# A change to a kernel

A Trainium2 kernel in raw Bass. Each change is traced through the code before it is run; then its result is given, and at the end why.

## The inputs

From the reference program:

~~~python
kernel_name = 'mk_xattn_seq_d2_seqx_r8_f318a0'
~~~

The reference program's inputs, by name, type and shape:

~~~text
x: float32 [64, 64, 128]
ctx_1024: float32 [64, 64, 128]
mask_BxS2_ik0: int32 [64, 64]
L0_xattn_w_qkv: float32 [128, 384]
L0_xattn_b_qkv: float32 [384]
L0_xattn_w_ckv: float32 [128, 256]
L0_xattn_b_ckv: float32 [256]
L0_xattn_g1: float32 [128]
L0_xattn_be1: float32 [128]
L0_xattn_g2: float32 [128]
L0_xattn_be2: float32 [128]
L0_xattn_gf: float32 [128]
L0_xattn_bf: float32 [128]
L0_xattn_w1: float32 [128, 512]
L0_xattn_b1: float32 [512]
L0_xattn_w2: float32 [512, 128]
L0_xattn_b2: float32 [128]
L1_xattn_ln_w: float32 [128]
L1_xattn_ln_b: float32 [128]
L1_xattn_wq: float32 [128, 128]
L1_xattn_bq: float32 [128]
L1_xattn_wk: float32 [128, 128]
L1_xattn_bk: float32 [128]
L1_xattn_wv: float32 [128, 128]
L1_xattn_bv: float32 [128]
L1_xattn_wo: float32 [128, 128]
L1_xattn_bo: float32 [128]
~~~

## The kernel

This version passes the check below. Parts that the changes do not touch are left out, as marked.

~~~python
from collections import namedtuple
from contextlib import ExitStack
import concourse.bass as bass
from concourse import mybir
ALU = mybir.AluOpType
ACT = mybir.ActivationFunctionType
AX_X = mybir.AxisListType.X
F32 = mybir.dt.float32
F16 = mybir.dt.float16
BF16 = mybir.dt.bfloat16
I32 = mybir.dt.int32
P = 128
B, T, D = 64, 64, 128
H, DH, F = 16, 8, 512
CB = 8
CHUNKS = B // CB
TOK = CB * T
TILES = TOK // P
FC = F // P
G = 4
HG = H // G
PARTS = 2
TERMS = 3
# ... lines 24 to 26 left out
PAIRS = H // 2
VW = 16
TOPS = 32
# ... lines 30 to 32 left out
N_VEC = 12 + FC
KEYMASK = 32768.0
FILL = 16 * TERMS * G
Body = namedtuple("Body", "reg base")
FIRST, LAST = -1, CHUNKS
SLOTS = 12
STARTS = ((FIRST, 8), (0, 8), (LAST, 4))
LAG = {"in": -1, "ffn": 0, "out": 1}
def after(i, n=1):
    return Body(i.reg, i.base + n)
def chunk(stage, i):
    return i.base - LAG[stage] + (0 if i.reg is None else i.reg)
def odd(stage, i):
    return (i.base - LAG[stage]) % 2
def runs(stage, i):
    return i.reg is not None or 0 <= i.base - LAG[stage] < CHUNKS
def unit_stage(t):
    return "ffn" if t < 5 else "out" if t < 9 else "in"
# ... lines 51 to 54 left out
def ahead(i, t, n):
    for _ in range(n):
        i, t = (after(i), 0) if t == SLOTS - 1 else (i, t + 1)
# ... lines 58 to 84 stand in the diff
POOLED = [("keep", "ffn"), ("mask_row", "ffn"), ("gain", "ffn"), ("offset", "ffn"), ("x1_b2", "ffn"),
          ("x2_bo", "ffn")]
SIDES = []
for _t in range(SLOTS):
    if _t in NAT:
# ... lines 90 to 102 stand in the diff
        whole = sum(happens(n, s, a) for a in range(FIRST, b) for n, s in events if who in (None, READER.get(n)))
        part = [e for e in events[:names.index(name) + 1] if who in (None, READER.get(e[0]))]
        return whole + sum(happens(n, s, b) for n, s in part if b >= FIRST)
    n = upto(i.base)
    if i.reg is None:
        return n
    period = len([e for e in events if who in (None, READER.get(e[0]))])
    assert n > 0 and upto(i.base + 1) - n == period
    return i.reg * period + n
def some(count):
    return not isinstance(count, int) or count > 0
# ... lines 114 to 121 left out
C_IDB, C_EQ, C_HK, C_HQ = 0, P, 2 * P, 2 * P + T
# ... lines 123 to 144 left out
def xattn_program(nc, io, consts, out):
    ctx = ExitStack()
    with ctx:
        def sb(name, shape, dt=F32):
            return ctx.enter_context(nc.sbuf_tensor(name, shape, dt))
        def two(name, shape, dt=F32):
            return [sb(f"{name}{n}", shape, dt) for n in (0, 1)]
        def sem(name):
            return ctx.enter_context(nc.semaphore(name))
# ... lines 154 to 156 left out
        w2 = sb("w2", [P, FC, D])
        w_t = sb("w_t", [P, 4, D])
        vectors = sb("vectors", [N_VEC, P])
        cols = sb("cols", [P, N_VEC])
        (G1, BE1, GF, BF, LW, LB, BQ0, BK0, BKC, BQ1, BK1, BV1) = range(12)
# ... lines 162 to 173 left out
        identity_b = cstb[:, C_IDB:C_IDB + P]
# ... lines 175 to 179 left out
        normed_t = sb("normed_t", [P, TOK])
        normed_f = sb("normed_f", [P, TILES, D])
        normed_ft = sb("normed_ft", [P, TOK])
        ctx_t = two("ctx_t", [P, TOK])
        q_part = sb("q_part", [P, PARTS, TOK], F16)
        q_diag = sb("q_diag", [P, PARTS, CB, HG, T], F16)
        k_part = sb("k_part", [P, PARTS, CB, 2, T], F16)
        k1_part = sb("k1_part", [P, PARTS, TOK], F16)
        q_stack = two("q_stack", [P, G, CB, HG * T], F16)
        k_stack = two("k_stack", [P, G, CB, 2 * T], F16)
        q1_stack = sb("q1_stack", [P, G, CB, HG * T], F16)
        k1_stack = sb("k1_stack", [P, G, TOK], F16)
# ... lines 192 to 199 stand in the diff
        var_eps = {n: sb(f"var_eps_{n}", [P, TILES]) for n, _ in NORMS}
        rstd = {n: sb(f"rstd_{n}", [P, TILES]) for n, _ in NORMS}
        o_t = sb("o_t", [P, 4, 2, T])
        rden = sb("rden", [P, 32])
        o_nat = sb("o_nat", [P, 2, D])
        x1 = two("x1", [P, TILES, D])
        x2 = two("x2", [P, TILES, D])
        hidden = sb("hidden", [P, FC, TOK])
        k1_full = sb("k1_full", [P, TOK])
        mix_t = sb("mix_t", [P, TOK])
        mask_in = sb("mask_in", [P, TOK], I32)
        keep = sb("keep", [P, TOK])
        mask_row = two("mask_row", [P, TOK], F16)
        result = sb("result", [P, TILES, D])
        w_nat = k1_full
# ... lines 215 to 221 stand in the diff
        s_cols_read = sem("s_cols_read")
        s_wt = sem("s_wt")
        s_wt_read = sem("s_wt_read")
        s_setup = sem("s_setup")
        s_cast = sem("s_cast")
        s_x = sem("s_x")
        s_ctx = sem("s_ctx")
        s_mask = sem("s_mask")
        s_taken = sem("s_taken")
        s_var = sem("s_var")
        s_rstd = sem("s_rstd")
        s_norm = sem("s_norm")
        s_job = sem("s_job")
        s_act_job = sem("s_act_job")
        s_dve_job = sem("s_dve_job")
        s_hi = sem("s_hi")
        s_diag = sem("s_diag")
        s_k1_lo = sem("s_k1_lo")
        s_kst = sem("s_kst")
        s_qst = sem("s_qst")
        s_k1st = sem("s_k1st")
        s_q1st = sem("s_q1st")
# ... lines 244 to 249 stand in the diff
        s_o_t = sem("s_o_t")
        s_side = sem("s_side")
        s_side_read = sem("s_side_read")
        s_x1 = sem("s_x1")
        s_stored = sem("s_stored")
        s_step = sem("s_step")
        tokens = lambda a: a.rearrange("(c t b) q d -> c (b q) t d", c=CHUNKS, b=2)
# ... lines 257 to 288 left out
        def _(sp):
            def fill(stack, part, order, filled, terms=range(TERMS)):
                for t in terms:
                    for g in range(G):
                        rows = slice(HG * DH * g, HG * DH * (g + 1))
                        sp.dma_start(stack[HG * DH * t:HG * DH * (t + 1), g], part[rows, order[t]]).then_inc(filled, 16)
            def body(i):
                diag = q_diag[:].rearrange("p a b h q -> p a b (h q)")
                if runs("in", i):
                    c = chunk("in", i)
                    n_before = nth(RESIDUALS, after(i, -1), 5)
                    if some(n_before):
                        sp.wait_ge(s_x1, n_before)
                    sp.dma_start(x_in[odd("in", i)][:], x_d[c]).then_inc(s_x, 16)
                    if i.base != FIRST:
                        sp.wait_ge(s_act_job, nth(JOBS, after(i, -1), "ctx_t", "act"))
                    sp.dma_start(ctx_in[:], ctx_d[c]).then_inc(s_ctx, 16)
                if i.base == FIRST:
                    for dst, src in first_loads:
                        sp.dma_start(dst, src).then_inc(s_const, 16)
                if runs("ffn", i):
                    n_before = nth(POOLED, after(i, -1), "mask_row")
                    if some(n_before):
# ... lines 312 to 318 stand in the diff
                if runs("in", i):
                    sp.wait_ge(s_dve_job, nth(JOBS, i, "k0", "dve"))
                    fill(k_stack[odd("in", i)], k_part[:].rearrange("p a b s k -> p a b (s k)"), K_PART, s_kst)
                    sp.wait_ge(s_diag, nth(DIAGS, i, "q0_hi"))
                    fill(q_stack[odd("in", i)], diag, Q_PART, s_qst, (0, 1))
                    sp.wait_ge(s_diag, nth(DIAGS, i, "q0"))
                    fill(q_stack[odd("in", i)], diag, Q_PART, s_qst, (2,))
                if runs("ffn", i):
                    sp.wait_ge(s_k1_lo, chunk("ffn", i) + 1)
                    fill(k1_stack, k1_part, K_PART, s_k1st)
                    sp.dma_start(k1_stack[ROWS:ROWS + 1], mask_row[odd("ffn", i)][ROWS:ROWS + 1].unsqueeze(1).broadcast_to(
                        [1, G, TOK])).then_inc(s_k1st, 16)
                if runs("out", i):
                    sp.wait_ge(s_dve_job, nth(JOBS, i, "out", "dve"))
                    sp.dma_start(out_d[chunk("out", i)], result[:]).then_inc(s_stored, 16)
            pipeline(sp, body)
            sp.wait_ge(s_stored, 16 * (CHUNKS + 1))
# ... lines 336 to 342 stand in the diff
            def set_up():
                nc.gpsimd.memset(keep[:], 0.0).then_inc(s_stored, 16)
# ... lines 345 to 353 left out
            def body(i):
                if i.base == FIRST:
                    for dst, src in late_loads:
                        nc.gpsimd.dma_start(dst, src).then_inc(s_late, 16)
# ... lines 358 to 364 stand in the diff
                    pool.wait_ge(s_late, N_LATE)
                if runs("ffn", i):
                    o = odd("ffn", i)
                    nc.gpsimd.tensor_scalar(keep[:], mask_in[:], 0, 0, ALU.is_equal, ALU.is_equal).then_inc(s_pool, 1)
                    nc.gpsimd.tensor_scalar(mask_row[o][:], mask_in[:], 0, -KEYMASK, ALU.is_equal,
                                            ALU.mult).then_inc(s_pool, 1)
                    root(i, "x1")
                    pool.wait_ge(s_norm, nth(NORMS, i, "x1"))
                    nc.gpsimd.tensor_tensor(normed_f[:], normed_f[:], rows(row_g2), ALU.mult).then_inc(s_pool, 1)
                    pool.wait_ge(s_pool, nth(POOLED, i, "gain"))
                    nc.gpsimd.tensor_tensor(normed_f[:], normed_f[:], rows(row_be2), ALU.add).then_inc(s_pool, 1)
                    root(i, "x1_again")
                    nc.gpsimd.tensor_tensor(x1[o][:], x1[o][:], rows(row_b2), ALU.add).then_inc(s_pool, 1)
                    root(i, "x2")
# ... lines 379 to 385 stand in the diff
                act.wait_ge(s_job, nth(JOBS, i, name))
                return dense_bank[BANK[name]]
            def exp(i, t):
                act.wait_ge(s_scores_k, nth(UNITS, i, t))
                for n in (0, 1):
                    ins = nc.scalar.activation(
# ... lines 392 to 397 stand in the diff
                    act.wait_ge(s_side, nth(SIDES, i, ("nat", t)))
                half_of = (t + 1) % 2
                if layer(t) == 0:
                    dst = o_t[:, :, half_of, :].rearrange("p (s a) q -> p a s q", s=2)
                    src = mixed[:, 0:256].rearrange("p (a s q) -> p a s q", a=2, s=2)
                else:
                    dst = o_t[:, :, half_of, :]
                    src = mixed[:, 0:256].rearrange("p (g q) -> p g q", g=G)
                nc.scalar.copy(dst, src).then_inc(s_o_t, 1)
# ... lines 407 to 413 stand in the diff
                    side[:, 0:2 * P].rearrange("p (s t q) -> p s t q", s=2, t=2), ACT.Identity,
                    bias=cols[:, BV1:BV1 + 1]).then_inc(s_side_read, 1)
            def high(i, name, dst, src, bias):
                nc.scalar.activation(dst, src, ACT.Identity, bias=cols[:, bias:bias + 1]).then_inc(s_hi, 1)
            def keys(name, i):
                return job(i, name)[:].rearrange("p (b k) -> p b k", k=T)
            def scaled(i, name, dst, gain, offset):
# ... lines 421 to 470 stand in the diff
                        mix(i, t)
                    dense(i, t, "a")
                    dense(i, t, "b")
                    if unit:
                        copy_mixed(i, t)
                    if (i.base, t) == (FIRST, 11):
                        act.wait_ge(s_wt, 1)
                        nc.scalar.copy(w_t[:].rearrange("p w n -> p (w n)"), dense_bank[1][:]).then_inc(s_wt_read, 1)
            act.wait_ge(s_cols, 1)
            nc.scalar.copy(cols[:], query_bank[1][:, 0:N_VEC]).then_inc(s_cols_read, 1)
            act.wait_ge(s_cols_read, 1)
            act.wait_ge(s_setup, N_FILLS)
            pipeline(act, body)
        @block.tensor
        def _(pe):
# ... lines 486 to 489 left out
            def open_job(i, name):
                before, other = job_before(i, name)
                if before.base >= FIRST:
                    who = READER[other]
                    pe.wait_ge(s_act_job if who == "act" else s_dve_job, nth(JOBS, before, other, who))
                return dense_bank[BANK[name]]
            def transposes(i, name, src):
# ... lines 497 to 499 left out
                ins.then_inc(s_job, 1)
            def product(i, name, w, src):
                b = open_job(i, name)
                nc.tensor.matmul(b[:], w, src[:], start=True, stop=True).then_inc(s_job, 1)
            def by_tokens(i, name, src_t, w):
                b = open_job(i, name)
                for n in range(TILES):
                    ins = nc.tensor.matmul(b[:, n * D:(n + 1) * D], src_t[:, n * P:(n + 1) * P], w, start=True,
                                           stop=True)
# ... lines 509 to 541 stand in the diff
                if (t, where) == (8, "b") and runs("ffn", i):
# ... lines 543 to 566 stand in the diff
                    pe.wait_ge(s_kst if t == 9 else s_k1st, (FILL if t == 9 else FILL + 16) * (c + 1))
                    pe.wait_ge(s_qst if t == 9 else s_q1st, FILL * (c + 1))
                for n in (0, 1):
                    n_before = 2 * (nth(UNITS, i, t) - 1) - 1 + n
                    if some(n_before):
                        pe.wait_ge(s_taken, n_before)
                    if layer(t) == 0:
                        nc.tensor.matmul(
                            query_bank[n][:].rearrange("p (a k) -> p a k", a=4)[:, :, 0:T], eye_query,
                            hide_key.unsqueeze(1).broadcast_to([P, 4, T]), start=True, stop=False,
                            skip_group_check=True)
                        for a in range(4):
                            g, half_of = 2 * n + a // 2, a % 2
                            ins = nc.tensor.matmul(
                                query_bank[n][:, a * P:(a + 1) * P],
                                q_stack[o][0:ROWS, g, b, P * half_of:P * half_of + P],
                                k_stack[o][0:ROWS, g, b, :], start=False, stop=(a == 3),
                                skip_group_check=True)
                    else:
                        s = 2 * b + n
                        for a in range(PAIRS):
                            ins = nc.tensor.matmul(
                                query_bank[n][:, a * T:(a + 1) * T],
                                q1_stack[:, a // 2, s, P * (a % 2):P * (a % 2) + P],
                                k1_stack[:, a // 2, s * T:(s + 1) * T], start=(a == 0), stop=(a == PAIRS - 1),
                                skip_group_check=True)
                    ins.then_inc(s_scores_q, 1)
            def by_key(i, t):
                b, o = place(t), odd(unit_stage(t), i)
                for n in (0, 1):
                    for m in (0, 1):
# ... lines 598 to 601 left out
                        else:
                            for s in (0, 1):
                                at = 2 * b + s
                                nc.tensor.matmul(
# ... lines 606 to 625 stand in the diff
                if some(n_before):
                    pe.wait_ge(s_side_read, n_before)
                for n in range(4):
                    ins = nc.tensor.transpose(side[:, n * P:(n + 1) * P], o_t[:, n].rearrange("p b q -> p (b q)"),
                                              identity)
                ins.then_inc(s_side, 1)
            def to_features(i, t):
                n_before = nth(SIDES, i, ("back", t)) - 1
                if some(n_before):
                    pe.wait_ge(s_side_read, n_before)
                for s in (0, 1):
                    ins = nc.tensor.transpose(side[:, s * P:(s + 1) * P], o_nat[:, s, :], identity)
                ins.then_inc(s_side, 1)
            def values(i, t):
                pe.wait_ge(s_probs, nth(UNITS, i, t))
                n_before = nth(UNITS, i, t) - 1
                if some(n_before):
                    pe.wait_ge(s_o_t, n_before)
# ... lines 644 to 651 left out
                else:
                    for h in range(H):
                        j, g = h % 4, h // 4
                        ins = nc.tensor.matmul(
                            mixed[32 * j:32 * j + 32, T * g:T * g + T],
                            v1[:, b, h].rearrange("p s w -> p (s w)"), pr[:, h, :], start=True, stop=True)
                ins.then_inc(s_mixed, 1)
            def body(i):
                for t in range(SLOTS):
                    unit = runs(unit_stage(t), i)
                    if (i.base, t) == (FIRST, 8):
                        pe.wait_ge(s_cast, 4)
                        pe.wait_ge(s_setup, N_FILLS)
# ... lines 665 to 670 stand in the diff
                        to_tokens(i, t)
# ... lines 672 to 685 stand in the diff
                                                      identity)
                        ins.then_inc(s_wt, 1)
# ... lines 688 to 690 left out
        def _(dve):
            steps = [0]
            def step(ins):
                steps[0] += 1
                ins.then_inc(s_step, 1)
                dve.wait_ge(s_step, steps[0])
            def set_up():
                dve.wait_ge(s_const, N_CONST)
                dve.wait_ge(s_late, N_LATE)
                dve.wait_ge(s_setup, N_FILLS)
# ... lines 701 to 704 left out
            def job(i, name):
                dve.wait_ge(s_job, nth(JOBS, i, name))
                return dense_bank[BANK[name]]
            def flat(a):
                return a[:].rearrange("p t d -> p (t d)")
            def norm_stats(i, name, src):
# ... lines 711 to 716 left out
                nc.vector.tensor_scalar(var_eps[name][:], mean_var[name][:, :, 1], EPS, None,
                                        ALU.add).then_inc(s_var, 1)
# ... lines 719 to 724 left out
            def low(i, name, src, bias, hi, lo):
                dve.wait_ge(s_hi, nth(HIGHS, i, name))
                nc.vector.scalar_tensor_tensor(out=lo, in0=src, scalar=cols[:, bias:bias + 1], in1=hi, op0=ALU.add,
                                               op1=ALU.subtract).then_inc(s_dve_job, 1)
            def diagonal(a):
                for s in range(HG):
                    ins = nc.vector.tensor_scalar(
                        q_diag[:, a, :, s, :], q_part[:, a, :].rearrange("p (b q) -> p b q", q=T),
                        hh_mask[:, s:s + 1], None, ALU.mult)
                ins.then_inc(s_diag, 1)
# ... lines 735 to 741 stand in the diff
                    nc.vector.tensor_reduce(maxima[:, w * n:w * n + w],
# ... lines 743 to 754 stand in the diff
                    o, tile = odd(NAT[t], i), place(t - 1) // 2
                    nat = side[:].rearrange("p (s e) -> p s e", s=2)
                    for s in (0, 1):
                        ins = nc.vector.reciprocal(rden[:, 8 * s:8 * s + 8], nat[:, s, VW * s + DH:256:32])
                    step(ins)
                    for s in (0, 1):
                        num = nat[:, s].rearrange("p (a w) -> p a w", w=32)[:, :, VW * s:VW * s + DH]
                        ins = nc.vector.tensor_tensor(
                            o_nat[:, 0, :].rearrange("p (a s d) -> p a s d", s=2, d=DH)[:, :, s, :], num,
                            rden[:, 8 * s:8 * s + 8].unsqueeze(2).broadcast_to([P, PAIRS, DH]), ALU.mult)
                    ins.then_inc(s_side_read, 1)
                    dve.wait_ge(s_side_read, nth(SIDES, i, ("nat", t)))
                    nc.vector.tensor_tensor(x1[o][:, tile, :], x_in[o][:, tile, :], o_nat[:, 0, :],
                                            ALU.add).then_inc(s_x1, 1)
                else:
                    nat = side[:].rearrange("p (h s w) -> p h s w", h=H, s=2)
                    both = rden[:].rearrange("p (h s) -> p h s", s=2)
                    step(nc.vector.reciprocal(both, nat[:, :, :, DH]))
                    for s in (0, 1):
                        ins = nc.vector.tensor_tensor(
# ... lines 775 to 813 stand in the diff
                        ALU.add).then_inc(s_dve_job, 1)
                if (t, where) == (5, "a") and runs("ffn", i):
                    dve.wait_ge(s_x1, nth(RESIDUALS, i, 5))
# ... lines 817 to 852 stand in the diff
                    unit = runs(unit_stage(t), i) or (i.base, t) in STARTS
                    if (i.base, t) == (FIRST, 8):
# ... lines 855 to 869 stand in the diff
        "L0_xattn_g1", "L0_xattn_be1", "L0_xattn_g2", "L0_xattn_be2", "L0_xattn_gf", "L0_xattn_bf", "L0_xattn_w1",
        "L0_xattn_b1", "L0_xattn_w2", "L0_xattn_b2", "L1_xattn_ln_w", "L1_xattn_ln_b", "L1_xattn_wq", "L1_xattn_bq",
# ... lines 872 to 887 left out
~~~

## The check

Each version is built for the chip and then run in the instruction-level simulator with its race detector on. The run must end, and the outputs must be finite and agree with the reference within bounds. A version can fail by a data race, a semaphore race, a deadlock, NaN or inf, wrong values, a read of memory that it has not written, or a refusal by the build. The simulator fills memory that was never written with NaN and refuses most reads of bytes that still belong to an earlier tile.

## Change 1, to the kernel above

~~~diff
--- before.py
+++ after.py
@@ -58,27 +58,24 @@
         if not runs(unit_stage(t), i):
             return None
     return i, t
-def behind(i, t):
-    return (i, t - 1) if t else (after(i, -1), SLOTS - 1)
 JOB_LIST = [
-    ("q1", 0, "a", "out", 1, "dve"),
-    ("ctx_t", 1, "a", "in", 0, "act"), ("k_ctx", 1, "b", "in", 0, "dve"),
-    ("x_t", 2, "a", "in", 0, "act"), ("k0", 2, "b", "in", 0, "dve"),
-    ("q0", 3, "a", "in", 0, "dve"),
-    ("v0a", 4, "a", "in", 0, "dve"), ("v0b", 5, "a", "in", 0, "dve"),
-    ("f_t", 7, "b", "ffn", 1, "act"),
+    ("ctx_t", 0, "b", "in", 0, "act"), ("k_ctx", 1, "a", "in", 0, "dve"),
+    ("x_t", 1, "b", "in", 0, "act"), ("k0", 2, "a", "in", 0, "dve"),
+    ("q0", 2, "b", "in", 0, "dve"),
+    ("v0a", 3, "a", "in", 0, "dve"), ("v0b", 4, "a", "in", 0, "dve"),
+    ("k1", 6, "a", "ffn", 1, "dve"), ("f_t", 7, "b", "ffn", 1, "act"),
     ("w1_0", 8, "b", "ffn", 0, "act"), ("w1_1", 8, "b", "ffn", 1, "act"),
     ("w1_2", 8, "b", "ffn", 0, "act"), ("w1_3", 8, "b", "ffn", 1, "act"),
-    ("w2", 9, "b", "ffn", 0, "dve"), ("k1", 10, "a", "ffn", 1, "dve"),
-    ("v1", 10, "b", "ffn", 0, "act"), ("x2_t", 11, "b", "ffn", 1, "act"),
-    ("out", 11, "c", "out", 1, "dve")]
+    ("v1", 9, "a", "ffn", 0, "act"), ("w2", 9, "b", "ffn", 1, "dve"),
+    ("out", 11, "a", "out", 0, "dve"), ("x2_t", 11, "a", "ffn", 1, "act"),
+    ("q1", 11, "b", "ffn", 1, "dve")]
 JOBS = [(name, stage) for name, _, _, stage, _, _ in JOB_LIST]
 BANK = {name: bank for name, _, _, _, bank, _ in JOB_LIST}
 READER = {name: who for name, _, _, _, _, who in JOB_LIST}
 UNITS = [(t, unit_stage(t)) for t in range(SLOTS)]
 NORMS = [("x", "in"), ("x1", "ffn"), ("x1_again", "ffn"), ("x2", "ffn")]
-HIGHS = [("q1", "out"), ("k_ctx", "in"), ("k0", "in"), ("q0", "in"), ("k1", "ffn")]
-DIAGS = [("q1_hi", "out"), ("q1", "out"), ("q0_hi", "in"), ("q0", "in")]
+HIGHS = [("k_ctx", "in"), ("k0", "in"), ("q0", "in"), ("k1", "ffn"), ("q1", "ffn")]
+DIAGS = [("q1", "out"), ("q0_hi", "in"), ("q0", "in"), ("q1_hi", "ffn")]
 NAT = {1: "ffn", 3: "ffn", 5: "ffn", 7: "out", 9: "out", 11: "in"}
 BACK = (8, 10)
 RESIDUALS = [(t, NAT[t]) for t in (1, 3, 5, 11)]
@@ -90,13 +87,8 @@
         SIDES.append((("nat", _t), NAT[_t]))
     if _t in BACK:
         SIDES.append((("back", _t), "out"))
-    SIDES.append((("top", _t), "top"))
 def happens(name, stage, b):
-    i = Body(None, b)
-    if stage == "top":
-        t = name[1]
-        return (runs(unit_stage(t), i) or (b, t) in STARTS) and ahead(i, t, 1) is not None
-    return runs(stage, i)
+    return runs(stage, Body(None, b))
 def nth(events, i, name, who=None):
     names = [e[0] for e in events]
     def upto(b):
@@ -192,8 +184,8 @@
         v0 = two("v0", [P, CB, H, VW])
         v1 = sb("v1", [P, TILES, H, 2, VW])
         probs = two("probs", [P, H, T])
-        top = sb("top", [P, 2, PAIRS])
-        top_rep = two("top_rep", [P, TOPS], BF16)
+        top = two("top", [P, 2, PAIRS])
+        top_rep = [sb(f"top_rep{n}", [P, TOPS], BF16) for n in range(3)]
         top_row = two("top_row", [P, P], BF16)
         stat6 = sb("stat6", [P, TILES, 6])
         mean_var = {n: sb(f"mean_var_{n}", [P, TILES, 2]) for n, _ in NORMS}
@@ -215,7 +207,7 @@
         spread_in = hidden
         bank = [ctx.enter_context(nc.psum_tensor(f"bank{n}", [P, 512], F32)) for n in range(8)]
         query_bank, key_bank, dense_bank, side, mixed = bank[0:2], bank[2:4], bank[4:6], bank[6], bank[7]
-        side_rows = side[0:TOPS, 0:P // 2].bitcast(BF16)
+        turned = mixed[0:TOPS, 256:256 + P // 2].bitcast(BF16)
         s_const = sem("s_const")
         s_late = sem("s_late")
         s_cols = sem("s_cols")
@@ -244,6 +236,8 @@
         s_pool = sem("s_pool")
         s_scores_q = sem("s_scores_q")
         s_top = sem("s_top")
+        s_turned = sem("s_turned")
+        s_row = sem("s_row")
         s_scores_k = sem("s_scores_k")
         s_probs = sem("s_probs")
         s_mixed = sem("s_mixed")
@@ -312,7 +306,7 @@
                         sp.wait_ge(s_pool, n_before)
                     sp.dma_start(mask_in[:], mask_d[chunk("ffn", i)].partition_broadcast(P)).then_inc(s_mask, 16)
                 if runs("out", i):
-                    sp.wait_ge(s_diag, nth(DIAGS, i, "q1_hi"))
+                    sp.wait_ge(s_diag, nth(DIAGS, after(i, -1), "q1_hi"))
                     fill(q1_stack, diag, Q_PART, s_q1st, (0, 1))
                     sp.wait_ge(s_diag, nth(DIAGS, i, "q1"))
                     fill(q1_stack, diag, Q_PART, s_q1st, (2,))
@@ -336,7 +330,7 @@
         @block.gpsimd
         def _(pool):
             fills = [(half[:], -0.5), (v0[0][:], 0.0), (v0[1][:], 0.0), (top_row[0][:], 0.0), (top_row[1][:], 0.0),
-                     (top_rep[0][:], 0.0), (top_rep[1][:], 0.0)]
+                     (top_rep[0][:], 0.0), (top_rep[1][:], 0.0), (top_rep[2][:], 0.0)]
             fills += [(v0[n][:, :, :, DH:DH + 1], 1.0) for n in (0, 1)]
             fills += [(v1[:], 0.0), (v1[0:T, :, :, 0, DH:DH + 1], 1.0), (v1[T:P, :, :, 1, DH:DH + 1], 1.0),
                       (k1_stack[ROWS:P], 0.0), (q1_stack[ROWS:P], 0.0), (q1_stack[ROWS:ROWS + 1], KEYMASK)]
@@ -358,7 +352,7 @@
                     set_up()
                 if runs("ffn", i):
                     pool.wait_ge(s_mask, 16 * (chunk("ffn", i) + 1))
-                    pool.wait_ge(s_dve_job, nth(JOBS, after(i, -1), "out", "dve"))
+                    pool.wait_ge(s_dve_job, nth(JOBS, after(i, -1), "q1", "dve"))
                 if runs("in", i):
                     root(i, "x")
                 if i.base == 0:
@@ -379,7 +373,7 @@
                     pool.wait_ge(s_norm, nth(NORMS, i, "x2"))
                     nc.gpsimd.tensor_tensor(x2[o][:], x2[o][:], rows(row_bo), ALU.add).then_inc(s_pool, 1)
             pipeline(pool, body)
-        N_FILLS = 15
+        N_FILLS = 16
         @block.scalar
         def _(act):
             def job(i, name):
@@ -392,6 +386,9 @@
                         probs[t % 2][:, 8 * n:8 * n + 8].rearrange("p h q -> p (h q)"), key_bank[n][:],
                         ACT.Exp, scale=SCALE)
                 ins.then_inc(s_probs, 1)
+            def copy_rows(i, t):
+                act.wait_ge(s_turned, nth(UNITS, i, t))
+                nc.scalar.copy(top_row[t % 2][0:TOPS], turned).then_inc(s_row, 1)
             def copy_mixed(i, t):
                 act.wait_ge(s_mixed, nth(UNITS, i, t))
                 if t % 2:
@@ -407,7 +404,7 @@
             def mix(i, t):
                 act.wait_ge(s_side, nth(SIDES, i, ("back", t)))
                 if i.base > 0:
-                    act.wait_ge(s_job, nth(JOBS, after(i, -1), "out"))
+                    act.wait_ge(s_job, nth(JOBS, after(i, -1), "q1"))
                 at = 2 * P * BACK.index(t)
                 nc.scalar.activation(
                     mix_t[:, at:at + 2 * P].rearrange("p (t s q) -> p s t q", t=2, s=2),
@@ -421,50 +418,50 @@
                 nc.scalar.activation(dst[:], job(i, name)[:], ACT.Identity, scale=cols[:, gain:gain + 1],
                                      bias=cols[:, offset:offset + 1]).then_inc(s_act_job, 1)
             def dense(i, t, where):
-                if (t, where) == (0, "a") and runs("out", i):
-                    n_before = nth(DIAGS, after(i, -1), "q0")
-                    if some(n_before):
-                        act.wait_ge(s_diag, n_before)
-                    high(i, "q1", q_part[:, 0], job(i, "q1")[:], BQ1)
+                if (t, where) == (0, "b") and runs("in", i):
+                    nc.scalar.copy(ctx_t[odd("in", i)][:], job(i, "ctx_t")[:]).then_inc(s_act_job, 1)
                 if (t, where) == (1, "a") and runs("in", i):
-                    nc.scalar.copy(ctx_t[odd("in", i)][:], job(i, "ctx_t")[:]).then_inc(s_act_job, 1)
-                if (t, where) == (1, "b") and runs("in", i):
                     if i.base > FIRST:
                         act.wait_ge(s_kst, FILL * chunk("in", i))
                     high(i, "k_ctx", k_part[:, 0, :, 1, :], keys("k_ctx", i), BKC)
+                if (t, where) == (1, "b") and runs("in", i):
+                    scaled(i, "x_t", normed_t, G1, BE1)
                 if (t, where) == (2, "a") and runs("in", i):
-                    scaled(i, "x_t", normed_t, G1, BE1)
+                    high(i, "k0", k_part[:, 0, :, 0, :], keys("k0", i), BK0)
                 if (t, where) == (2, "b") and runs("in", i):
-                    high(i, "k0", k_part[:, 0, :, 0, :], keys("k0", i), BK0)
-                if (t, where) == (3, "a") and runs("in", i):
                     n_before = nth(DIAGS, i, "q1")
                     if some(n_before):
                         act.wait_ge(s_diag, n_before)
                     high(i, "q0", q_part[:, 0], job(i, "q0")[:], BQ0)
+                if (t, where) == (6, "a") and runs("ffn", i):
+                    act.wait_ge(s_dve_job, nth(JOBS, i, "k1", "dve"))
+                    if i.base > 0:
+                        act.wait_ge(s_k1st, (FILL + 16) * chunk("ffn", i))
+                    nc.scalar.copy(k1_part[:, 0], k1_full[:]).then_inc(s_hi, 1)
                 if (t, where) == (7, "b") and runs("ffn", i):
                     scaled(i, "f_t", normed_ft, GF, BF)
                 if (t, where) == (8, "b") and runs("ffn", i):
                     if i.base > 0:
-                        act.wait_ge(s_job, nth(JOBS, after(i, -1), "out"))
+                        act.wait_ge(s_job, nth(JOBS, after(i, -1), "q1"))
                     for f in range(FC):
                         nc.scalar.activation(hidden[:, f, :], job(i, f"w1_{f}")[:], ACT.Gelu,
                                              bias=cols[:, B1 + f:B1 + f + 1]).then_inc(s_act_job, 1)
-                if (t, where) == (10, "a") and runs("ffn", i):
-                    act.wait_ge(s_dve_job, nth(JOBS, i, "k1", "dve"))
-                    if i.base > 0:
-                        act.wait_ge(s_k1st, (FILL + 16) * chunk("ffn", i))
-                    nc.scalar.copy(k1_part[:, 0], k1_full[:]).then_inc(s_hi, 1)
-                if (t, where) == (10, "b") and runs("ffn", i):
+                if (t, where) == (9, "a") and runs("ffn", i):
                     src = job(i, "v1")[:].rearrange("p (t h d) -> p t h d", t=TILES, d=DH)
                     for s in (0, 1):
                         r = slice(T * s, T * s + T)
                         ins = nc.scalar.copy(v1[r, :, :, s, 0:DH], src[r])
                     ins.then_inc(s_act_job, 1)
+                if (t, where) == (11, "a") and runs("ffn", i):
+                    scaled(i, "x2_t", normed_ft, LW, LB)
                 if (t, where) == (11, "b") and runs("ffn", i):
-                    scaled(i, "x2_t", normed_ft, LW, LB)
+                    act.wait_ge(s_diag, nth(DIAGS, i, "q0"))
+                    high(i, "q1", q_part[:, 0], job(i, "q1")[:], BQ1)
             def body(i):
                 for t in range(SLOTS):
                     unit = runs(unit_stage(t), i)
+                    if (unit or (i.base, t) in STARTS) and ahead(i, t, 1):
+                        copy_rows(*ahead(i, t, 1))
                     if unit:
                         exp(i, t)
                     if t in BACK and runs("out", i):
@@ -509,33 +506,32 @@
                 ins.then_inc(s_job, 1)
             def dense(i, t, where):
                 o = odd("in", i)
-                if (t, where) == (0, "a") and runs("out", i):
-                    pe.wait_ge(s_act_job, nth(JOBS, after(i, -1), "x2_t", "act"))
-                    product(i, "q1", w_t[:, 0, :], normed_ft)
-                if (t, where) == (1, "a") and runs("in", i):
+                if (t, where) == (0, "b") and runs("in", i):
                     pe.wait_ge(s_ctx, 16 * (chunk("in", i) + 1))
                     transposes(i, "ctx_t", ctx_in)
-                if (t, where) == (1, "b") and runs("in", i):
+                if (t, where) == (1, "a") and runs("in", i):
                     pe.wait_ge(s_act_job, nth(JOBS, i, "ctx_t", "act"))
                     product(i, "k_ctx", w_ckv[:, 0:D], ctx_t[o])
-                if (t, where) == (2, "a") and runs("in", i):
+                if (t, where) == (1, "b") and runs("in", i):
                     pe.wait_ge(s_norm, nth(NORMS, i, "x"))
                     transposes(i, "x_t", normed)
-                if (t, where) == (2, "b") and runs("in", i):
+                if (t, where) == (2, "a") and runs("in", i):
                     pe.wait_ge(s_act_job, nth(JOBS, i, "x_t", "act"))
                     product(i, "k0", w_qkv[:, D:2 * D], normed_t)
-                if (t, where) == (3, "a") and runs("in", i):
+                if (t, where) == (2, "b") and runs("in", i):
                     product(i, "q0", w_qkv[:, 0:D], normed_t)
-                if t in (4, 5) and where == "a" and runs("in", i):
-                    name = ("v0a", "v0b")[t - 4]
+                if t in (3, 4) and where == "a" and runs("in", i):
+                    name = ("v0a", "v0b")[t - 3]
                     b = open_job(i, name)
                     for n in range(4):
-                        at = slice((4 * (t - 4) + n) * T, (4 * (t - 4) + n + 1) * T)
+                        at = slice((4 * (t - 3) + n) * T, (4 * (t - 3) + n + 1) * T)
                         nc.tensor.matmul(b[0:T, n * D:(n + 1) * D], normed_t[:, at], w_qkv[:, 2 * D:3 * D],
                                          start=True, stop=True)
                         ins = nc.tensor.matmul(b[T:P, n * D:(n + 1) * D], ctx_t[o][:, at], w_ckv[:, D:2 * D],
                                                start=True, stop=True)
                     ins.then_inc(s_job, 1)
+                if (t, where) == (6, "a") and runs("ffn", i):
+                    product(i, "k1", w_t[:, 1, :], ctx_t[odd("ffn", i)])
                 if (t, where) == (7, "b") and runs("ffn", i):
                     pe.wait_ge(s_norm, nth(NORMS, i, "x1_again"))
                     transposes(i, "f_t", normed_f)
@@ -543,24 +539,24 @@
                     pe.wait_ge(s_act_job, nth(JOBS, i, "f_t", "act"))
                     for f in range(FC):
                         product(i, f"w1_{f}", w1[:, f * P:(f + 1) * P], normed_ft)
+                if (t, where) == (9, "a") and runs("ffn", i):
+                    by_tokens(i, "v1", ctx_t[odd("ffn", i)], w_t[:, 2, :])
                 if (t, where) == (9, "b") and runs("ffn", i):
                     b = open_job(i, "w2")
-                    pe.wait_ge(s_act_job, nth(JOBS, i, "w1_3", "act"))
                     for n in range(TILES):
                         for f in range(FC):
                             ins = nc.tensor.matmul(b[:, n * D:(n + 1) * D], hidden[:, f, n * P:(n + 1) * P],
                                                    w2[:, f, :], start=(f == 0), stop=(f == FC - 1))
                     ins.then_inc(s_job, 1)
-                if (t, where) == (10, "a") and runs("ffn", i):
-                    product(i, "k1", w_t[:, 1, :], ctx_t[odd("ffn", i)])
-                if (t, where) == (10, "b") and runs("ffn", i):
-                    by_tokens(i, "v1", ctx_t[odd("ffn", i)], w_t[:, 2, :])
-                if (t, where) == (11, "b") and runs("ffn", i):
+                if (t, where) == (11, "a") and runs("out", i):
+                    pe.wait_ge(s_side_read, nth(SIDES, i, ("back", 10)))
+                    by_tokens(i, "out", mix_t, w_t[:, 3, :])
+                if (t, where) == (11, "a") and runs("ffn", i):
                     pe.wait_ge(s_norm, nth(NORMS, i, "x2"))
                     transposes(i, "x2_t", normed_f)
-                if (t, where) == (11, "c") and runs("out", i):
-                    pe.wait_ge(s_side_read, nth(SIDES, i, ("back", 10)))
-                    by_tokens(i, "out", mix_t, w_t[:, 3, :])
+                if (t, where) == (11, "b") and runs("ffn", i):
+                    pe.wait_ge(s_act_job, nth(JOBS, i, "x2_t", "act"))
+                    product(i, "q1", w_t[:, 0, :], normed_ft)
             def by_query(i, t):
                 c, b, o = chunk(unit_stage(t), i), place(t), odd(unit_stage(t), i)
                 if t in (5, 9):
@@ -606,20 +602,21 @@
                                     key_bank[n][T * s:T * s + T, 256 * m:256 * m + 256],
                                     k1_stack[:, 2 * n + m, at * T:(at + 1) * T], q1_stack[:, 2 * n + m, at, :],
                                     start=(m == 0), stop=False, skip_group_check=True)
-                j, slot = behind(i, t)
-                pe.wait_ge(s_side_read, nth(SIDES, j, ("top", slot)))
+                if ahead(i, t, 1):
+                    top_to_rows(*ahead(i, t, 1))
+                pe.wait_ge(s_row, nth(UNITS, i, t))
                 to_keys = C_S1 if layer(t) else C_S0
                 for a in range(PAIRS):
                     ins = nc.tensor.matmul(key_bank[a // 4][:, P * (a % 4):P * (a % 4) + P],
                                            spread[:, to_keys + P * a:to_keys + P * a + P], top_row[t % 2][:],
                                            start=False, stop=(a % 4 == 3), skip_group_check=True)
                 ins.then_inc(s_scores_k, 1)
-            def top_to_rows(i, t, slot):
+            def top_to_rows(i, t):
                 pe.wait_ge(s_top, nth(UNITS, i, t))
-                n_before = nth(SIDES, slot[0], ("top", slot[1])) - 1
+                n_before = nth(UNITS, i, t) - 2
                 if some(n_before):
-                    pe.wait_ge(s_side_read, n_before)
-                nc.tensor.transpose(side_rows, top_rep[t % 2][:], identity_b).then_inc(s_side, 1)
+                    pe.wait_ge(s_o_t, n_before)
+                nc.tensor.transpose(turned, top_rep[t % 3][:], identity_b).then_inc(s_turned, 1)
             def to_tokens(i, t):
                 pe.wait_ge(s_o_t, nth(UNITS, i, t) - 1 if runs(unit_stage(t), i) else nth(UNITS, i, t))
                 n_before = nth(SIDES, i, ("nat", t)) - 1
@@ -665,6 +662,8 @@
                         pe.wait_ge(s_late, N_LATE)
                     if (i.base, t) in STARTS:
                         by_query(i, t + 1)
+                        by_query(i, t + 2)
+                        top_to_rows(i, t + 1)
                     if unit:
                         by_key(i, t)
                     if t in NAT and runs(NAT[t], i):
@@ -672,14 +671,11 @@
                     if t in BACK and runs("out", i):
                         to_features(i, t)
                     dense(i, t, "a")
-                    if (unit or (i.base, t) in STARTS) and ahead(i, t, 1):
-                        top_to_rows(*ahead(i, t, 1), (i, t))
-                    if (unit or (i.base, t) in STARTS) and ahead(i, t, 2):
-                        by_query(*ahead(i, t, 2))
+                    if (unit or (i.base, t) in STARTS) and ahead(i, t, 3):
+                        by_query(*ahead(i, t, 3))
                     dense(i, t, "b")
                     if unit:
                         values(i, t)
-                    dense(i, t, "c")
                     if (i.base, t) == (FIRST, 11):
                         for n in range(4):
                             ins = nc.tensor.transpose(dense_bank[1][:, n * D:(n + 1) * D], w_nat[:, n * D:(n + 1) * D],
@@ -735,7 +731,7 @@
             def take_top(i, t):
                 dve.wait_ge(s_scores_q, 2 * nth(UNITS, i, t) - 1)
                 w = 4 if layer(t) == 0 else 8
-                maxima = top[:].rearrange("p n a -> p (n a)")
+                maxima = top[t % 2][:].rearrange("p n a -> p (n a)")
                 for n in (0, 1):
                     if n == 1:
                         dve.wait_ge(s_scores_q, 2 * nth(UNITS, i, t))
@@ -743,12 +739,9 @@
                                             query_bank[n][:].rearrange("p (a k) -> p a k", a=w), AX_X, ALU.max,
                                             negate=True).then_inc(s_taken, 1)
                 dve.wait_ge(s_taken, 2 * nth(UNITS, i, t))
-                step(nc.vector.tensor_copy(top_rep[t % 2][:, 0:2 * w], maxima[:, 0:2 * w]))
-                nc.vector.tensor_tensor(top_rep[t % 2][:, 2 * w:4 * w], maxima[:, 0:2 * w],
-                                        top_rep[t % 2][:, 0:2 * w], ALU.subtract).then_inc(s_top, 1)
-            def copy_rows(i, t, slot):
-                dve.wait_ge(s_side, nth(SIDES, slot[0], ("top", slot[1])))
-                nc.vector.tensor_copy(top_row[t % 2][0:TOPS], side_rows).then_inc(s_side_read, 1)
+                step(nc.vector.tensor_copy(top_rep[t % 3][:, 0:2 * w], maxima[:, 0:2 * w]))
+                nc.vector.tensor_tensor(top_rep[t % 3][:, 2 * w:4 * w], maxima[:, 0:2 * w],
+                                        top_rep[t % 3][:, 0:2 * w], ALU.subtract).then_inc(s_top, 1)
             def normalize(i, t):
                 dve.wait_ge(s_side, nth(SIDES, i, ("nat", t)))
                 if layer(t - 1) == 0:
@@ -775,39 +768,35 @@
                             o_nat[:, s, :].rearrange("p (h d) -> p h d", d=DH), nat[:, :, s, 0:DH],
                             both[:, :, s].unsqueeze(2).broadcast_to([P, H, DH]), ALU.mult)
                     ins.then_inc(s_side_read, 1)
+            def by_key_rows(a):
+                return a.rearrange("p (b k) -> p b k", k=T)
             def dense(i, t, where):
                 o, f = odd("in", i), odd("ffn", i)
                 if (t, where) == (0, "a") and runs("out", i):
-                    low(i, "q1", job(i, "q1")[:], BQ1, q_part[:, 0], q_part[:, 1])
-                    dve.wait_ge(s_qst, FILL * (chunk("ffn", i) + 1 if runs("ffn", i) else CHUNKS))
-                    diagonal(0)
-                if (t, where) == (0, "b") and runs("out", i):
-                    dve.wait_ge(s_dve_job, nth(JOBS, i, "q1", "dve"))
+                    dve.wait_ge(s_dve_job, nth(JOBS, after(i, -1), "q1", "dve"))
                     diagonal(1)
-                if (t, where) == (1, "a") and runs("in", i):
+                if (t, where) == (0, "b") and runs("in", i):
                     dve.wait_ge(s_x, 16 * (chunk("in", i) + 1))
                     norm_stats(i, "x", x_in[o])
-                if (t, where) == (1, "b") and runs("in", i):
-                    low(i, "k_ctx", job(i, "k_ctx")[:].rearrange("p (b k) -> p b k", k=T), BKC,
-                        k_part[:, 0, :, 1, :], k_part[:, 1, :, 1, :])
+                if (t, where) == (1, "a") and runs("in", i):
                     if i.base > FIRST:
-                        dve.wait_ge(s_job, nth(JOBS, after(i, -1), "out"))
+                        dve.wait_ge(s_job, nth(JOBS, after(i, -1), "q1"))
                     norm_rows(i, "x", x_in[o], normed)
+                    low(i, "k_ctx", by_key_rows(job(i, "k_ctx")[:]), BKC, k_part[:, 0, :, 1, :], k_part[:, 1, :, 1, :])
+                if (t, where) == (2, "a") and runs("in", i):
+                    low(i, "k0", by_key_rows(job(i, "k0")[:]), BK0, k_part[:, 0, :, 0, :], k_part[:, 1, :, 0, :])
                 if (t, where) == (2, "b") and runs("in", i):
-                    low(i, "k0", job(i, "k0")[:].rearrange("p (b k) -> p b k", k=T), BK0, k_part[:, 0, :, 0, :],
-                        k_part[:, 1, :, 0, :])
-                if (t, where) == (3, "a") and runs("in", i):
                     low(i, "q0", job(i, "q0")[:], BQ0, q_part[:, 0], q_part[:, 1])
                     if i.base > 0:
                         dve.wait_ge(s_q1st, FILL * (chunk("out", i) + 1))
                     elif i.base > FIRST:
                         dve.wait_ge(s_qst, FILL * chunk("in", i))
                     diagonal(0)
-                if (t, where) == (3, "b") and runs("in", i):
+                if (t, where) == (3, "a") and runs("in", i):
                     dve.wait_ge(s_dve_job, nth(JOBS, i, "q0", "dve"))
                     diagonal(1)
-                if t in (4, 5) and where == "a" and runs("in", i):
-                    name, b = ("v0a", "v0b")[t - 4], 4 * (t - 4)
+                if t in (3, 4) and where == "ab"[t == 3] and runs("in", i):
+                    name, b = ("v0a", "v0b")[t - 3], 4 * (t - 3)
                     nc.vector.tensor_tensor(
                         v0[o][:, b:b + 4, :, 0:DH], job(i, name)[:].rearrange("p (b h d) -> p b h d", b=4, d=DH),
                         row_bv0[:].rearrange("p (h d) -> p h d", d=DH).unsqueeze(1).broadcast_to([P, 4, H, DH]),
@@ -817,36 +806,40 @@
                     norm_stats(i, "x1", x1[f])
                 if (t, where) == (5, "b") and runs("ffn", i):
                     if i.base > 0:
-                        dve.wait_ge(s_job, nth(JOBS, after(i, -1), "out"))
+                        dve.wait_ge(s_job, nth(JOBS, after(i, -1), "q1"))
                     norm_rows(i, "x1", x1[f], normed_f)
+                if (t, where) == (6, "a") and runs("ffn", i):
+                    if i.base > 0:
+                        dve.wait_ge(s_hi, nth(HIGHS, after(i, -1), "k1"))
+                    dve.wait_ge(s_pool, nth(POOLED, i, "keep"))
+                    nc.vector.scalar_tensor_tensor(
+                        out=k1_full[:], in0=job(i, "k1")[:], scalar=cols[:, BK1:BK1 + 1], in1=keep[:], op0=ALU.add,
+                        op1=ALU.mult).then_inc(s_dve_job, 1)
                 if (t, where) == (6, "b") and runs("ffn", i):
                     dve.wait_ge(s_pool, nth(POOLED, i, "offset"))
                     norm_stats(i, "x1_again", normed_f)
                 if (t, where) == (7, "a") and runs("ffn", i):
                     norm_rows(i, "x1_again", normed_f, normed_f)
+                if (t, where) == (8, "b") and runs("ffn", i):
+                    dve.wait_ge(s_hi, nth(HIGHS, i, "k1"))
+                    nc.vector.tensor_tensor(k1_part[:, 1], k1_full[:], k1_part[:, 0], ALU.subtract).then_inc(s_k1_lo, 1)
                 if (t, where) == (9, "b") and runs("ffn", i):
                     dve.wait_ge(s_pool, nth(POOLED, i, "x1_b2"))
                     nc.vector.tensor_tensor(flat(x2[f]), job(i, "w2")[:], flat(x1[f]), ALU.add).then_inc(s_dve_job, 1)
                     dve.wait_ge(s_dve_job, nth(JOBS, i, "w2", "dve"))
                     norm_stats(i, "x2", x2[f])
                 if (t, where) == (10, "a") and runs("ffn", i):
-                    if i.base > 0:
-                        dve.wait_ge(s_hi, nth(HIGHS, after(i, -1), "k1"))
-                    dve.wait_ge(s_pool, nth(POOLED, i, "keep"))
-                    nc.vector.scalar_tensor_tensor(
-                        out=k1_full[:], in0=job(i, "k1")[:], scalar=cols[:, BK1:BK1 + 1], in1=keep[:], op0=ALU.add,
-                        op1=ALU.mult).then_inc(s_dve_job, 1)
-                if (t, where) == (10, "b") and runs("ffn", i):
                     norm_rows(i, "x2", x2[f], normed_f)
-                if (t, where) == (11, "a") and runs("ffn", i):
-                    dve.wait_ge(s_hi, nth(HIGHS, i, "k1"))
-                    nc.vector.tensor_tensor(k1_part[:, 1], k1_full[:], k1_part[:, 0], ALU.subtract).then_inc(s_k1_lo, 1)
-                if (t, where) == (11, "c") and runs("out", i):
+                if (t, where) == (11, "a") and runs("out", i):
                     dve.wait_ge(s_pool, nth(POOLED, after(i, -1), "x2_bo"))
                     if i.base > 1 or i.reg is not None:
                         dve.wait_ge(s_stored, 16 * (chunk("out", i) + 1))
                     nc.vector.tensor_tensor(flat(result), job(i, "out")[:], flat(x2[odd("out", i)]),
                                             ALU.add).then_inc(s_dve_job, 1)
+                if (t, where) == (11, "b") and runs("ffn", i):
+                    low(i, "q1", job(i, "q1")[:], BQ1, q_part[:, 0], q_part[:, 1])
+                    dve.wait_ge(s_qst, FILL * (chunk("in", i) + 1 if runs("in", i) else CHUNKS))
+                    diagonal(0)
             def body(i):
                 steps[0] = 0
                 for t in range(SLOTS):
@@ -855,15 +848,13 @@
                         set_up()
                     if (i.base, t) in STARTS:
                         take_top(i, t + 1)
+                        take_top(i, t + 2)
                     if t in NAT and runs(NAT[t], i):
                         normalize(i, t)
                     dense(i, t, "a")
-                    if unit and ahead(i, t, 1):
-                        copy_rows(*ahead(i, t, 1), (i, t))
-                    if unit and ahead(i, t, 2):
-                        take_top(*ahead(i, t, 2))
+                    if unit and ahead(i, t, 3):
+                        take_top(*ahead(i, t, 3))
                     dense(i, t, "b")
-                    dense(i, t, "c")
                 dve.sem_clear(s_step)
             pipeline(dve, body)
 _INS = ["x", "ctx_1024", "mask_BxS2_ik0", "L0_xattn_w_qkv", "L0_xattn_b_qkv", "L0_xattn_w_ckv", "L0_xattn_b_ckv",
~~~

### Trace

1. Hunks, in order.
- `behind` is deleted. `JOB_LIST` is rescheduled: k1 moves to 6a, v1 to 9a, out to 11a bank 0, q1 to 11b of the "ffn" stage. `HIGHS` and `DIAGS` are reordered.
- The "top" entries leave `SIDES`.
- `top` becomes two buffers and `top_rep` three.
- `turned` is in bank 7 (`mixed`), columns 256 to 319, rows 0 to 31. It replaces `side_rows` in bank 6.
- `s_turned` and `s_row` are new.
- SP waits for `q1_hi` of the previous body. Pool waits on job q1, and there are 16 fills.
- ACT takes over `copy_rows`, and its dense slots move.
- PE: dense slots move, the w1_3 wait goes, `top_to_rows` moves inside `by_key`, and `by_query` runs three units ahead.
- DVE: `take_top` runs three ahead, and k1 low moves from 11a to 8b.

2. Which units run? CHUNKS is 8. Base -1 runs units 9 to 11; base 0 runs 0 to 4 and 9 to 11; bases 1 to 6 run all; base 7 runs 0 to 8; base 8 runs 5 to 8. `STARTS` sits before each new segment. For (-1, 8), `take_top` handles 9 and 10, then 11 by `ahead(i, t, 3)`, then one per slot. `top_to_rows` handles 9 at the start and the rest from `by_key`. `copy_rows` handles each unit once. So `s_top`, `s_turned` and `s_row` all agree with `nth(UNITS, ...)`.

3. Fill count: one `top_rep[2]` memset is added, and 15 becomes 16. The two agree.

4. Is the operand legal? `turned` is a bf16 PSUM transpose of [128, 32] into [32, 128], 256 bytes at a 4-byte boundary, with pairs aligned. ACT reads bf16 from PSUM, which is allowed. A transpose of 2-byte elements clears the bank's written bits, but the printed layer 1 matmuls in `mixed` all use start=True. The layer 0 ones are left out.

5. Is `top_rep[t % 3]` overwritten too early? `take_top(x)` writes the slot of x-3. It waits for `by_query(x)`, issued at slot x-3. The transpose of x-3 was issued in `by_key(x-4)`, earlier on PE, whose matmuls complete in order. 12 is divisible by 3, so the wrap keeps the rotation. This holds.

6. Is `top_row[t % 2]` safe? `copy_rows(t+1)` waits for the transpose of t+1, which PE issues in `by_key(t)`, after `by_key(t-1)` has read that buffer. It is safe.

7. Can `values` collide with ACT's read of `turned` in bank 7? `values(t)` waits for `s_probs` of t. ACT issues `copy_rows(t+1)` before `exp(t)` and is strict FIFO, so the read is over.

8. Can the transpose of t+1 overwrite `turned` while ACT reads unit t's rows? In `by_key(t)` the order is `top_to_rows(*ahead(i, t, 1))`, then `pe.wait_ge(s_row, nth(UNITS, i, t))`. So only the wait on `s_o_t` with `nth(UNITS, i, t) - 2` can protect it. In the middle, for t+1, that count is the copy_mixed of t-1. ACT issued `copy_rows(t)` before that in slot t-1, so the middle trips are ordered.

9. The first trip, base -1.
- PE slot 8: `by_query(9)`, `by_query(10)`, `top_to_rows(9)` with n_before = 1 - 2 = -1, then `by_query(11)`, which waits only on `s_taken`.
- PE slot 9: `by_key(9)` writes key banks and calls `top_to_rows(10)`. There n_before = 2 - 2 = 0, and `some(0)` is false, so no wait is emitted. It waits for `s_top >= 2`, raised by DVE from the scores alone. It then writes `turned`. Only afterwards does it wait for `s_row >= 1`.
- ACT slot 8: `copy_rows(9)` waits for `s_turned >= 1`, then reads `turned` and increments `s_row`.
- No ACT increment at or after that copy is awaited by PE before the second transpose. The dense calls at (8, "b") and (9, "a") need "ffn", which does not run at base -1. DVE's `take_top(10)` needs `s_scores_q` and nothing from ACT. The left-out lines of `by_key` are its layer 0 matmul branch.
So the PE write of unit 10's rows and the ACT read of unit 9's rows share bytes in bank 7 with nothing to order them.

10. Do the other starts repeat it? At (0, 8), unit 10 has nth = 10 and waits for `s_o_t >= 8`, the copy_mixed of unit 4, already finished; `copy_rows(9)` is not covered. At (8, 4) units 5 and 6 behave alike. The first start transpose itself against the last `copy_mixed` is closed: `to_tokens` at base 0 slot 5 waits for `s_o_t >= 8`, and base 7 slot 9 waits for that segment's last unit.

11. The removed w1_3 wait: w2 now uses bank 1, whose preceding job is w1_3, read by ACT. `open_job` therefore waits for that same ACT count, and `hidden` is complete.

12. k1 low at 8b releases SP's fill of `k1_stack`. Does unit 8 of the previous chunk still read it in `by_key(8)`? In bases 1 to 6, DVE first runs `take_top` of unit 11, whose scores PE issues after `by_key(8)`. In base 7, `ahead(i, 8, 3)` is None, so that wait is absent. DVE's last PE wait is slot 7's transposes, and `s_hi` for k1 comes from slot 6. SP waits only for `s_k1_lo`, then writes `k1_stack` while `by_key(8)` may read it. This is a second unordered pair, much later.

13. Is there a deadlock? `top_to_rows(t+1)` needs ACT's slot t-1, which needs PE's slot t-1 and no later slot of PE. q1 at 11b needs x2_t from 11a. DVE's x2 `norm_rows` at 10a precedes it. No cycle appears.

14. Weighing: counts, rotation and operands hold. The missing order at segment starts is in the instruction stream on every schedule and is met first, at base -1 slots 8 and 9. The base 7 refill comes later and is the same kind. The forecast is a data race on `turned` in bank 7, between PE's transpose for unit 10 and ACT's copy for unit 9.

Verdict before the run: it fails with a data race (chance of passing: 6 in 100).

### Result

The version failed with a data race.

~~~text
PsumBankConflict: PSUM bank conflict (core 0): PE WRITE(bank7) and the earlier Activation READ(bank7) both use PSUM bank 7, partitions 0-31, and nothing orders them: the earlier instruction is Activation instruction #7 and engine PE is only synchronized with Activation instructions through #6.
Prior Instruction I-582 : ACT TensorCopy wait:S[s_turned]>=1 out=[dt.bfloat16@top_row1_set:[[128, 32], [1, 128]]] in=[dt.bfloat16@bank7_set+512:[[1024, 32], [1, 128]]]  update:S[s_row]++1
Current Instruction I-1356 :  PE Matmult wait:S[s_top]>=2 out=[dt.bfloat16@bank7_set+512:[[1024, 32], [1, 128]]] in=[dt.bfloat16@cstb_set:[[448, 128], [1, 128]], dt.bfloat16@top_rep1_set:[[32, 128], [1, 32]]] start_tensor_calc=True stop_tensor_calc=True is_transpose=True tile_size=(128, 32) tile_position=(0, 0)  update:S[s_turned]++1
~~~

## Trying a fix

Step 9 found it: I-582 is ACT's `copy_rows` for unit 9, I-1356 PE's transpose for unit 10, ordered by ACT only through #6. The `s_row` wait must precede `top_to_rows`. Step 12's base 7 `k1_stack` overwrite needs `by_key(8)` finished, hence the `s_scores_k` wait.

~~~diff
--- before.py
+++ after.py
@@ -603,7 +603,7 @@
                                     k1_stack[:, 2 * n + m, at * T:(at + 1) * T], q1_stack[:, 2 * n + m, at, :],
                                     start=(m == 0), stop=False, skip_group_check=True)
+                pe.wait_ge(s_row, nth(UNITS, i, t))
                 if ahead(i, t, 1):
                     top_to_rows(*ahead(i, t, 1))
-                pe.wait_ge(s_row, nth(UNITS, i, t))
                 to_keys = C_S1 if layer(t) else C_S0
                 for a in range(PAIRS):
@@ -823,4 +823,5 @@
                 if (t, where) == (8, "b") and runs("ffn", i):
                     dve.wait_ge(s_hi, nth(HIGHS, i, "k1"))
+                    dve.wait_ge(s_scores_k, nth(UNITS, i, 8))
                     nc.vector.tensor_tensor(k1_part[:, 1], k1_full[:], k1_part[:, 0], ALU.subtract).then_inc(s_k1_lo, 1)
                 if (t, where) == (9, "b") and runs("ffn", i):
~~~

PE now writes `turned` for the next unit only after ACT has copied the current unit's rows, at every start. ACT issues that copy one slot earlier and needs only the earlier transpose, so no cycle arises. The `s_scores_k` wait carries through `s_k1_lo` to SP, and `by_key(8)` needs nothing from DVE's slot 8b. No count changes. The remaining risk is another hidden fault among the rescheduled jobs or in left-out lines. Chance of passing: 83 in 100.

The patched version passed the check.

The pass confirms the two waits together; neither was tested alone, and nothing was run on a chip. The moved `s_row` wait cures the race and gives up only the unsafe overlap at starts, since running segments were already ordered. The call of `top_to_rows` under `STARTS` needs no mending: `by_key` of the last unit already waited for its copy, and step 10 covers its `copy_mixed`. In bases 1 to 6 the `s_scores_k` wait repeats order that `take_top` gives.

## Why change 1 failed

Two engines' accesses of one bank and quadrant must be ordered, as the Trainium skill's page on PSUM asks. Before the change, `side_rows` was guarded by `nth(SIDES, ...) - 1` on `s_side_read`, which counted every earlier copy. A chip is exposed too: overlap raises `PSUM_COLLISION` and mostly corrupts the read, and a late copy takes the next unit's rows. Whether they overlap on a chip is not run.

The trace in hindsight. The forecast before the first run was right, and step 9 decided it. Step 10 is wrong about (0, 8). There "ffn" runs, so between `top_to_rows(9)` and `by_key(9)` PE issues the w1 products of (8, "b"). If `job_before` gives the previous job of the bank, `open_job` for w1_2 waits for ACT's read of w1_0, which ACT issues after `copy_rows(9)`, so that copy is covered. Step 8's "only" is too strong for the same reason: another wait of PE on later ACT work can order the pair as well. At (8, 4) no such job runs and the gap remains, so step 14's missing order holds at the first and last segment starts, not at all three. Step 11 rests on `job_before`, which is not printed; step 4 leaves the layer 0 `values` matmuls open. The patched version keeps the same job order and the same place for `turned`, so those doubts close for the simulator. Step 12's second fault is likely real but was not run alone; the patched version orders the refill after unit 8's reads.

To carry over. When a reused buffer loses its own reader count and leans on an earlier count of another semaphore, evaluate that count for the first units of every segment, and look for any other wait that orders the pair. There the guard can vanish, or count work that ended before the copy it should cover.
